# Whitening kernel: output stage rebuilt on 64-row block-diagonal matmuls with double-buffered PSUM, whole-image stores, whole-piece covariance, and a smaller shift sample

A Trainium2 kernel in raw Bass, reviewed for correctness before it was run.

## The reference

~~~python
import numpy as np
import jax
import jax.numpy as jnp
def _softmax(x, axis=-1):
    return jax.nn.softmax(x, axis=axis)
def _gelu(x):
    return jax.nn.gelu(x, approximate=True)
def _silu(x):
    return jax.nn.silu(x)
def _sigmoid(x):
    return jax.nn.sigmoid(x)
def _layernorm(x, axis=-1, eps=1e-05):
    m = jnp.mean(x, axis=axis, keepdims=True)
    v = jnp.var(x, axis=axis, keepdims=True)
    return (x - m) / jnp.sqrt(v + eps)
def _scatter_add(tgt, idx, src, axis=0):
    return tgt.at[idx].add(src)
def _segment_sum(src, seg, n):
    return jax.ops.segment_sum(src, seg, n)
kernel_name = 'mk_conv_seq_d1_conv_nchw512_r2_243efe'
def setup_inputs(seed: int=0):
    np.random.seed(seed)
    _w = jnp.asarray
    def _rec_inputs():
        import jax
        import jax.numpy as jnp
        _gk = jax.random.key(seed)
        x = -9.26e-05 + 0.9999 * jax.random.normal(jax.random.fold_in(_gk, 1), (32, 256, 48, 48), jnp.float32)
        return x
    x = _rec_inputs()
    def _L0_conv_setup():
        import jax, jax.numpy as jnp
        import numpy as np
        G = 32
        EPS = 1e-05
        N_ITER = 10
        def isqrt_newton_schulz(A, num_iters):
            B, dim, _ = A.shape
            normA = jnp.linalg.norm(A.reshape(B, -1), axis=1)[:, None, None]
            Y = A / normA
            I = jnp.eye(dim, dtype=A.dtype)[None]
            Z = jnp.broadcast_to(I, A.shape)
            for _ in range(num_iters):
                T = 0.5 * (3.0 * I - Z @ Y)
                Y = Y @ T
                Z = T @ Z
            return Z / jnp.sqrt(normA)
        key = jax.random.key(seed)
        kx, kw, kb = jax.random.split(key, 3)
        x = jax.random.normal(kx, (32, 256, 48, 48), dtype=jnp.float32)
        weight1 = jnp.eye(G, dtype=jnp.float32)[None] + 0.01 * jax.random.normal(kw, (1, G, G), dtype=jnp.float32)
        bias1 = 0.01 * jax.random.normal(kb, (1, G, 1), dtype=jnp.float32)
        return {'x': x, 'weight1': weight1, 'bias1': bias1}
    _L0_conv_all = _L0_conv_setup()
    _L0_conv_in = {k: v for k, v in _L0_conv_all.items() if k in ('weight1', 'bias1')}
    del _L0_conv_all
    return {'x': x, 'L0_conv_weight1': _L0_conv_in['weight1'], 'L0_conv_bias1': _L0_conv_in['bias1']}
def reference(x, L0_conv_weight1, L0_conv_bias1):
    import jax
    import jax.numpy as jnp
    def _L0_conv_ref(x, weight1, bias1):
        import jax, jax.numpy as jnp
        import numpy as np
        G = 32
        EPS = 1e-05
        N_ITER = 10
        def isqrt_newton_schulz(A, num_iters):
            B, dim, _ = A.shape
            normA = jnp.linalg.norm(A.reshape(B, -1), axis=1)[:, None, None]
            Y = A / normA
            I = jnp.eye(dim, dtype=A.dtype)[None]
            Z = jnp.broadcast_to(I, A.shape)
            for _ in range(num_iters):
                T = 0.5 * (3.0 * I - Z @ Y)
                Y = Y @ T
                Z = T @ Z
            return Z / jnp.sqrt(normA)
        N, C, H, W = x.shape
        x1 = x.reshape(N, C // G, G, H, W).transpose(0, 2, 1, 3, 4).reshape(N, G, -1)
        mean = x1.mean(-1, keepdims=True)
        xc = x1 - mean
        M = xc.shape[2]
        cov = xc @ xc.transpose(0, 2, 1) / M + EPS * jnp.eye(G, dtype=x.dtype)
        decorr = isqrt_newton_schulz(cov, N_ITER)
        y = weight1 @ decorr @ xc + bias1
        return y.reshape(N, G, C // G, H, W).transpose(0, 2, 1, 3, 4).reshape(N, C, H, W)
    def _gn(v, G=32, eps=1e-05):
        B_, C_, H_, W_ = v.shape
        g = v.reshape(B_, G, C_ // G, H_, W_)
        m = jnp.mean(g, axis=(2, 3, 4), keepdims=True)
        s = jnp.var(g, axis=(2, 3, 4), keepdims=True)
        return ((g - m) / jnp.sqrt(s + eps)).reshape(v.shape)
    def _ln_c(v, eps=1e-06):
        m = jnp.mean(v, axis=1, keepdims=True)
        s = jnp.var(v, axis=1, keepdims=True)
        return (v - m) / jnp.sqrt(s + eps)
    def _ln_t(v, eps=1e-05):
        m = jnp.mean(v, axis=-1, keepdims=True)
        s = jnp.var(v, axis=-1, keepdims=True)
        return (v - m) / jnp.sqrt(s + eps)
    def _to_tokens(v):
        B_, C_, H_, W_ = v.shape
        return v.reshape(B_, C_, H_ * W_).transpose(0, 2, 1)
    def _from_tokens(t, like):
        B_, C_, H_, W_ = like.shape
        return t.transpose(0, 2, 1).reshape(B_, C_, H_, W_)
    x = _L0_conv_ref(x, L0_conv_weight1, L0_conv_bias1)
    return x
_drawn_inputs = setup_inputs
def setup_inputs(seed=0):
    import zlib
    import numpy as np
    out = dict(_drawn_inputs(seed))
    spreads = {}
    factors = {'L0_conv_bias1': 5.583}
    for name, (base, spread) in spreads.items():
        noise = np.random.default_rng([zlib.crc32(name.encode()), seed]).standard_normal(out[name].shape)
        drawn = base * np.exp(spread * noise) if base else spread * noise
        out[name] = jnp.asarray(drawn.astype(out[name].dtype))
    for name, factor in factors.items():
        out[name] = (out[name] * factor).astype(out[name].dtype)
    return out
~~~

## The kernel before

This version passed the check below.

~~~python
from contextlib import ExitStack
import concourse.bass as bass
from concourse import mybir
FP32 = mybir.dt.float32
FP32R = mybir.dt.float32r
ALU = mybir.AluOpType
ACT = mybir.ActivationFunctionType
AX = mybir.AxisListType
IMAGES, CHANNELS, PIXELS = 32, 256, 48 * 48
G = 32
P = 128
BLOCKS = P // G
HALVES = CHANNELS // P
SAMPLES = CHANNELS // G * PIXELS
EPS = 1e-5
NEWTON = 10
PAIR = 2
PAIRS = IMAGES // PAIR
SLOTS = 8
PERIOD = SLOTS // PAIR
Q = PAIR * G
SHIFT_PIXELS = PIXELS // 2
PIECES = 3
PIECE = PIXELS // PIECES
IMAGE_PIECES = HALVES * PIECES
TILES = PIECE // G
TILE = G + 4
SHIFT_AT = 1
CENTRE_PARTS = 2
CENTRES = HALVES * CENTRE_PARTS
FILL = 2
BANK = 512
STRIPS = 4
SECTION = PIXELS // STRIPS
STRIP = SECTION // PIECES
GATHER, NORM, NEXT_0 = 0, 1, 2
FOLD = NEXT_0 + 1 + 2 * (NEWTON - 1)
SPREAD = FOLD + 1
STEPS = SPREAD + 1
ASIDE = NEXT_0 + 8
EXTRA = [int(ASIDE <= t < ASIDE + 4) for t in range(STEPS)]
DVE_OPS = [m + e for m, e in zip([4, 5] + [1] * (STEPS - 3) + [2], EXTRA)]
DVE_TOTAL = sum(DVE_OPS)
PLACES = [1, 2] + list(range(4, STEPS + 2))
FLAT = PAIR * IMAGE_PIECES
STEP_AT = {place: t for t, place in enumerate(PLACES)}
assert PLACES[-1] == 2 * FLAT
def works(*places):
    return [[(w[0], *map(int, w[1:].split("."))) for w in place.split()] for place in places]
BULK = works("", "T1.0", "T1.1", "", "T1.2", "T1.3 T1.4",
             "T1.5", "T1.6", "T1.7", "T1.8", "T1.9 E0", "T1.10",
             "T1.11 T2.0", "T2.1", "T2.2", "T2.3", "T2.4", "T2.5",
             "T2.6", "T2.7", "T2.8", "T2.9", "E1", "T2.10 T2.11")
CENTRE_AT = (1, 2, 3, 4)
FILL_SCALAR = {(0, 0): [(2, "sum")], (0, 1): [(2, (0, 1))], (0, 2): [(2, (2, 3))], (0, 3): [(3, "sum")],
               (1, 0): [(3, (0,))], (1, 1): [(3, (1,))], (1, 2): [(3, (2,))], (1, 3): [(3, (3,))],
               (1, 4): [(4, "sum")], (1, 5): [(4, (0, 1))], (1, 6): [(4, (2,))], (1, 7): [(4, (3,)), (5, "sum")],
               (1, 10): [(5, (0, 1))], (1, 11): [(5, (2, 3))]}
FILL_SHIFT = {(0, 2): 1, (0, 7): 2, (1, 0): 3, (1, 5): 4, (1, 10): 5}
C_COV, C_REST, C_OUTER, C_NORM = 0, G, G + 4, 2 * G + 4
C_PRODUCT, C_NEXT, C_SPREAD, C_OFFSET = 0, G, 2 * Q, 0
def dve_after(step):
    return sum(DVE_OPS[:step + 1])
def dve_needed(step):
    return dve_after(step - 1) - EXTRA[step - 1]
def whiten(nc, x, weight, bias, out):
    x_v = x.rearrange("n (h p) a b -> n p h (a b)", h=HALVES)
    out_v = out.rearrange("n (h b p) (j a) w -> n h j p b (a w)", h=HALVES, b=STRIPS, j=STRIPS)
    ctx = ExitStack()
    with ctx:
        def sb(name, shape, dt=FP32):
            return ctx.enter_context(nc.sbuf_tensor(name, shape, dt))
        def pb(name, shape):
            return ctx.enter_context(nc.psum_tensor(name, shape, FP32))
        def sem(name):
            return ctx.enter_context(nc.semaphore(name))
        xs = [sb(f"image{i}", [P, HALVES, PIXELS]) for i in range(SLOTS)]
        xt = [sb(f"transposed{i}", [P, TILES, TILE]) for i in range(IMAGE_PIECES)]
        junk = sb("junk", [P, SHIFT_PIXELS], mybir.dt.bfloat16)
        eye = sb("eye", [P, P])
        eye_col = sb("eye_col", [P, G])
        mean_col = sb("mean_col", [P, G])
        shift_mat = sb("shift_mat", [P, P])
        blocks = sb("blocks", [P, BLOCKS, G])
        pick = sb("pick", [Q, PAIR, BLOCKS, G])
        eps_eye = sb("eps_eye", [Q, G])
        eye15 = sb("eye15", [Q, G])
        w_nat = sb("w_nat", [P, G])
        w_t = sb("w_t", [P, G])
        b_col = sb("b_col", [P, 1])
        shift_sum = sb("shift_sum", [P, 2])
        shift = sb("shift", [P, 2])
        stats = sb("stats", [P, 2, PAIR, G + 1])
        d_col = sb("d_col", [Q, 1])
        d_mask = sb("d_mask", [Q, PAIR])
        outer = sb("outer", [Q, G])
        cov = sb("cov", [Q, G])
        cov_sq = sb("cov_sq", [Q, G])
        col_all = sb("col", [P, 11])
        col = col_all[0:Q, :]
        yz = sb("yz", [Q, 2, G])
        t_mat = sb("t_mat", [Q, G])
        folded = sb("folded", [Q, BLOCKS, G])
        apply_w = sb("apply_w", [P, 2, PAIR, G])
        y_bias = sb("y_bias", [P, 2, PAIR])
        credits = sb("credits", [P, 24])
        ROW, ROOT, RECIP, TWICE, HALF_RN, HALF_ROOT, RECIP2, QUOTIENT, RSQ = (col[:, i:i + 1] for i in range(9))
        cov_ps = pb("cov_ps", [P, 2, BANK])
        y_ps = pb("y_ps", [P, STRIPS, BANK])
        chain_ps = pb("chain_ps", [P, BANK])
        shift_ps = pb("shift_ps", [P, BANK])
        consts_in = sem("consts_in")
        first_in = sem("first_in")
        loaded = [[sem(f"loaded{i}_{h}") for h in range(HALVES)] for i in range(SLOTS)]
        stored = [[sem(f"stored{i}_{h}") for h in range(HALVES)] for i in range(SLOTS)]
        eye_ready = sem("eye_ready")
        setup_pool = sem("setup_pool")
        setup_dve = sem("setup_dve")
        shift_mat_ready = sem("shift_mat_ready")
        consts_ready = sem("consts_ready")
        summed = sem("summed")
        shift_ready = sem("shift_ready")
        shift_copied = sem("shift_copied")
        centred = sem("centred")
        transposed = sem("transposed")
        cov_done = sem("cov_done")
        cov_read = sem("cov_read")
        chain_pe = sem("chain_pe")
        chain_dve = sem("chain_dve")
        chain_act = sem("chain_act")
        y_done = sem("y_done")
        y_read = sem("y_read")
        block = ctx.enter_context(nc.Block())
        def exists(r, c):
            return not isinstance(r, int) or 0 <= c < PAIRS
        def image(r, c, i):
            return PAIR * PERIOD * r + PAIR * c + i
        def slot_of(c, i):
            return PAIR * (c % PERIOD) + i
        def later(c, i, d):
            return c + (i + d) // PAIR, (i + d) % PAIR
        def filling(r, c):
            return isinstance(r, int) and c < FILL
        def places(r, c):
            for f in range(FLAT):
                for m in range(2):
                    if f == 0 and m == 0:
                        t, pair = STEP_AT[2 * FLAT], c - 2
                    else:
                        t, pair = STEP_AT.get(2 * f + m), c - 1
                    yield f, m, t if exists(r, pair) else None, pair
        def output_at(c, f):
            pair, flat = (c - 2, f - 1) if f else (c - 3, FLAT - 1)
            return pair, flat // IMAGE_PIECES, flat % IMAGE_PIECES
        def phases(eng, phase):
            for c in range(PAIRS + 3):
                phase(0, c)
        @block.sync
        def _(sp):
            for n in range(SLOTS):
                for h in range(HALVES):
                    a = 0
                    if n == h == 0:
                        a = SHIFT_PIXELS
                        sp.dma_start(xs[n][:, h, 0:a], x_v[n, :, h, 0:a]).then_inc(first_in, 16)
                    sp.dma_start(xs[n][:, h, a:], x_v[n, :, h, a:]).then_inc(loaded[n][h], 16)
                if n == PAIR - 1:
                    for b in range(BLOCKS):
                        sp.dma_start(w_nat[G * b:G * (b + 1), :], weight[0]).then_inc(consts_in, 16)
                        sp.dma_start(b_col[G * b:G * (b + 1), :], bias[0]).then_inc(consts_in, 16)
            def store(n, h, q, strip):
                sp.wait_ge(y_read, IMAGE_PIECES * n + PIECES * h + q + 1 + 2)
                slot = xs[n % SLOTS][:, h, :].rearrange("p (b s) -> p b s", b=STRIPS)
                for j in range(STRIPS):
                    rows = slice(P // STRIPS * j, P // STRIPS * (j + 1))
                    sp.dma_start(out_v[n, h, j, :, :, strip], slot[rows, :, strip]).then_inc(stored[n % SLOTS][h], 16)
            def load_next(n, h):
                sp.wait_ge(stored[n % SLOTS][h], 16 * STRIPS * (n // SLOTS) + 16 * STRIPS)
                sp.dma_start(xs[n % SLOTS][:, h, :], x_v[n + SLOTS, :, h, :]).then_inc(loaded[n % SLOTS][h], 16)
            for n in range(IMAGES):
                for h in range(HALVES):
                    if n == IMAGES - 1:
                        for q in range(PIECES):
                            store(n, h, q, slice(STRIP * q, STRIP * (q + 1)))
                    else:
                        store(n, h, PIECES - 1, slice(0, SECTION))
                    before = HALVES * n + h - 1
                    if 0 <= before and before // HALVES + SLOTS < IMAGES:
                        load_next(before // HALVES, before % HALVES)
            for n in range(SLOTS):
                for h in range(HALVES):
                    stores = IMAGES // SLOTS + (PIECES - 1 if n == SLOTS - 1 else 0)
                    sp.wait_ge(stored[n][h], 16 * STRIPS * stores)
        @block.gpsimd
        def _(pool):
            nc.gpsimd.memset(eye[:], 0.0).then_inc(setup_pool, 1)
            pool.wait_ge(setup_pool, 1)
            nc.gpsimd.affine_select(out=eye[:], in_=eye[:], compare_op=ALU.not_equal, fill=1.0, base=0,
                                    pattern=[[-1, P]], channel_multiplier=1).then_inc(eye_ready, 1)
        @block.scalar
        def _(act):
            def sum_shift(r, c, i):
                n = image(r, c, i)
                if isinstance(n, int) and n == 0:
                    act.wait_ge(first_in, 16)
                else:
                    act.wait_ge(loaded[slot_of(c, i)][0], 16 * (r + c // PERIOD) + 16)
                nc.scalar.activation(junk[:], xs[slot_of(c, i)][:, 0, 0:SHIFT_PIXELS], ACT.Identity,
                                     accum_out=shift_sum[:, i:i + 1]).then_inc(summed, 1)
            def centre(r, c, i, k):
                n = image(r, c, i)
                h, o = k // CENTRE_PARTS, k % CENTRE_PARTS * (PIXELS // CENTRE_PARTS)
                if k == 0:
                    act.wait_ge(shift_ready, n + 1)
                    nc.scalar.copy(shift[:, i:i + 1], shift_ps[:, 0:1]).then_inc(shift_copied, 1)
                    act.wait_ge(shift_copied, n + 1 + 1)
                part = xs[slot_of(c, i)][:, h, o:o + PIXELS // CENTRE_PARTS]
                if not (isinstance(n, int) and n == k == 0):
                    act.wait_ge(loaded[slot_of(c, i)][h], 16 * (r + c // PERIOD) + 16)
                nc.scalar.activation(part, part, ACT.Identity, bias=shift[:, i:i + 1]).then_inc(centred, 1)
            def output(r, c, i, q):
                m = IMAGE_PIECES * image(r, c, i) + q
                if i == 0 and q == 0:
                    act.wait_ge(chain_dve, DVE_TOTAL * (PERIOD * r + c) + DVE_TOTAL)
                act.wait_ge(y_done, m + 1)
                slot = xs[slot_of(c, i)][:, q // PIECES, :].rearrange("p (b s) -> p b s", b=STRIPS)
                strip = slice(STRIP * (q % PIECES), STRIP * (q % PIECES + 1))
                nc.scalar.activation(slot[:, :, strip], y_ps[:, :, 0:STRIP], ACT.Identity,
                                     bias=y_bias[:, c % 2, i:i + 1]).then_inc(y_read, 1)
            def root(r, c, half):
                s = PERIOD * r + c
                if half:
                    act.wait_ge(chain_dve, DVE_TOTAL * s + dve_after(NORM))
                    nc.scalar.activation(HALF_ROOT, HALF_RN, ACT.Sqrt, scale=0.5).then_inc(chain_act, 1)
                else:
                    act.wait_ge(chain_pe, STEPS * s + NORM + 1)
                    nc.scalar.activation(ROOT, chain_ps[0:Q, C_NORM:C_NORM + 1], ACT.Sqrt).then_inc(chain_act, 1)
            def phase(r, c):
                for f in range(FLAT):
                    i, q = f // IMAGE_PIECES, f % IMAGE_PIECES
                    if f in (1, 2) and exists(r, c - 1):
                        root(r, c - 1, f == 2)
                    done = output_at(c, f)
                    if exists(r, done[0]):
                        output(r, *done)
                    ahead = later(c, i, 2)
                    if filling(r, c):
                        for n, what in FILL_SCALAR.get((c, f), []):
                            if what == "sum":
                                sum_shift(0, n // PAIR, n % PAIR)
                            else:
                                for k in what:
                                    centre(0, n // PAIR, n % PAIR, k)
                    elif exists(r, ahead[0]):
                        if q == 0:
                            sum_shift(r, *ahead)
                        for k, at in enumerate(CENTRE_AT):
                            if q == at:
                                centre(r, *ahead, k)
            for i in range(PAIR):
                sum_shift(0, 0, i)
                for k in range(CENTRES):
                    centre(0, 0, i, k)
            phases(act, phase)
        @block.vector
        def _(dve):
            done = [0]
            def then(ins):
                done[0] += 1
                ins.then_inc(setup_dve, 1)
                dve.wait_ge(setup_dve, done[0])
            dve.wait_ge(eye_ready, 1)
            for b in range(BLOCKS):
                rows = slice(G * b, G * (b + 1))
                then(nc.vector.tensor_copy(eye_col[rows, :], eye[rows, rows]))
            for b in range(BLOCKS):
                then(nc.vector.tensor_scalar(shift_mat[:, G * b:G * (b + 1)], eye_col[:],
                                             -1.0 / (BLOCKS * SHIFT_PIXELS), None, ALU.mult))
            ahead = [shift_copied, shift_mat_ready] + [cov_read, y_read] * 2 + [cov_done] * IMAGE_PIECES
            for i, free in enumerate(ahead):
                nc.vector.memset(credits[:, i:i + 1], 0.0).then_inc(free, 1)
            for padded in (col_all, blocks):
                then(nc.vector.memset(padded[:], 0.0))
            for b in range(BLOCKS):
                then(nc.vector.memset(blocks[G * b:G * (b + 1), b, :], 1.0))
            for tiles in xt:
                then(nc.vector.memset(tiles[:, :, G:G + 1], 1.0))
            def transpose(r, c, i, k):
                q, part = k // 2, k % 2
                h, o = q // PIECES, q % PIECES
                a = PIECE // 2 * part
                of_half = PIECE * o + a
                if of_half % (PIXELS // CENTRE_PARTS) == 0:
                    dve.wait_ge(centred, CENTRES * image(r, c, i) + CENTRE_PARTS * h + of_half // (PIXELS // CENTRE_PARTS) + 1)
                if part == 0:
                    dve.wait_ge(cov_done, IMAGE_PIECES * image(r, c, i) + q + 1)
                dst = xt[q][:, TILES // 2 * part:TILES // 2 * (part + 1), 0:G]
                nc.vector.transpose(dst, xs[slot_of(c, i)][:, h, of_half:of_half + PIECE // 2]).then_inc(transposed, 1)
            def covariance_out(r, c, i):
                n = image(r, c, i)
                dve.wait_ge(cov_done, IMAGE_PIECES * (n + 1) + IMAGE_PIECES)
                nc.vector.tensor_copy(stats[:, c % 2, i, :], cov_ps[:, i, 0:G + 1]).then_inc(cov_read, 1)
            def chain(r, c, t):
                s = PERIOD * r + c
                at = [dve_after(t - 1) if t else 0]
                dve.wait_ge(chain_pe, STEPS * s + t + 1)
                def link(ins):
                    at[0] += 1
                    ins.then_inc(chain_dve, 1)
                    dve.wait_ge(chain_dve, DVE_TOTAL * s + at[0])
                product = chain_ps[0:Q, C_PRODUCT:C_PRODUCT + G]
                following = chain_ps[0:Q, C_NEXT:C_NEXT + 2 * G].rearrange("p (m g) -> p m g", m=2)
                if t == GATHER:
                    link(nc.vector.tensor_copy(d_col[:], chain_ps[0:Q, C_REST:C_REST + 1]))
                    link(nc.vector.scalar_tensor_tensor(out=outer[:], in0=chain_ps[0:Q, C_OUTER:C_OUTER + G],
                                                        scalar=d_col[:, 0:1], in1=eps_eye[:],
                                                        op0=ALU.mult, op1=ALU.subtract))
                    link(nc.vector.scalar_tensor_tensor(out=cov[:], in0=chain_ps[0:Q, C_COV:C_COV + G], scalar=1.0,
                                                        in1=outer[:], op0=ALU.mult, op1=ALU.subtract))
                    link(nc.vector.scalar_tensor_tensor(out=cov_sq[:], in0=cov[:], scalar=1.0, in1=cov[:],
                                                        op0=ALU.mult, op1=ALU.mult, accum_out=ROW))
                elif t == NORM:
                    dve.wait_ge(chain_act, 2 * s + 1)
                    link(nc.vector.reciprocal(RECIP, ROOT))
                    link(nc.vector.scalar_tensor_tensor(out=TWICE, in0=chain_ps[0:Q, C_NORM:C_NORM + 1], scalar=RECIP,
                                                        in1=ROOT, op0=ALU.mult, op1=ALU.add))
                    link(nc.vector.reciprocal(HALF_RN, TWICE))
                    link(nc.vector.tensor_scalar(yz[:, 0, :], cov[:], HALF_RN, 2.0, ALU.mult, ALU.mult))
                    link(nc.vector.scalar_tensor_tensor(
                        out=yz[:, 1, :], in0=yz[:, 0, :], scalar=-0.5, in1=eye15[:], op0=ALU.mult, op1=ALU.add))
                elif t == NEXT_0:
                    link(nc.vector.tensor_copy(yz[:, 0, :], following[:, 0, :]))
                elif t < FOLD and (t - NEXT_0) % 2 == 1:
                    link(nc.vector.scalar_tensor_tensor(out=t_mat[:], in0=product, scalar=-0.5, in1=eye15[:],
                                                        op0=ALU.mult, op1=ALU.add))
                elif t < FOLD:
                    first = 1 if t == FOLD - 1 else 0
                    link(nc.vector.tensor_copy(yz[:, first:2], following[:, first:2]))
                elif t == FOLD:
                    link(nc.vector.tensor_scalar(
                        folded[:], chain_ps[0:Q, C_PRODUCT:C_PRODUCT + G].unsqueeze(1).to_broadcast([Q, BLOCKS, G]),
                        RSQ, None, ALU.mult))
                else:
                    if exists(r, c - 2):
                        dve.wait_ge(y_read, IMAGE_PIECES * image(r, c - 1, 0) + 2)
                    spread = chain_ps[:, C_SPREAD:C_SPREAD + PAIR * G].rearrange("p (i g) -> p i g", i=PAIR)
                    link(nc.vector.tensor_copy(apply_w[:, c % 2], spread))
                    link(nc.vector.tensor_scalar(y_bias[:, c % 2, :], chain_ps[:, C_OFFSET:C_OFFSET + PAIR], -1.0,
                                                 b_col[:, 0:1], ALU.mult, ALU.add))
                if t == ASIDE:
                    link(nc.vector.tensor_scalar(d_mask[:], blocks[0:Q, 0:PAIR, 0], d_col[:, 0:1], None, ALU.mult))
                elif t == ASIDE + 1:
                    dve.wait_ge(chain_act, 2 * s + 2)
                    link(nc.vector.reciprocal(RECIP2, HALF_ROOT))
                elif t == ASIDE + 2:
                    link(nc.vector.tensor_scalar(QUOTIENT, RECIP2, HALF_RN, 0.5, ALU.mult, ALU.mult))
                elif t == ASIDE + 3:
                    link(nc.vector.tensor_tensor(RSQ, QUOTIENT, HALF_ROOT, ALU.add))
            def phase(r, c):
                for f, m, t, pair in places(r, c):
                    if t is not None:
                        chain(r, pair, t)
                    for kind, n, *what in BULK[2 * f + m]:
                        target = later(c, 0, n)
                        if not exists(r, target[0]):
                            continue
                        if kind == "E":
                            covariance_out(r, *target)
                        else:
                            transpose(r, *target, *what)
            for k in range(2 * IMAGE_PIECES):
                transpose(0, 0, 0, k)
            then(nc.vector.tensor_scalar(mean_col[:], eye_col[:], 1.0 / SAMPLES, None, ALU.mult))
            then(nc.vector.tensor_scalar(eps_eye[:], eye_col[0:Q, :], EPS, None, ALU.mult))
            for b in range(BLOCKS):
                for i in range(PAIR):
                    then(nc.vector.tensor_copy(pick[:, i, b, :], eye[0:Q, G * i:G * (i + 1)]))
            then(nc.vector.tensor_scalar(eye15[:], eye_col[0:Q, :], 1.5, None, ALU.mult))
            dve.wait_ge(consts_in, 16 * 2 * BLOCKS)
            then(nc.vector.transpose(w_t[:], w_nat[:]))
            nc.vector.memset(credits[:, len(ahead):len(ahead) + 1], 0.0).then_inc(consts_ready, 1)
            phases(dve, phase)
        @block.tensor
        def _(pe):
            def shift_of(r, c, i):
                n = image(r, c, i)
                pe.wait_ge(summed, n + 1)
                pe.wait_ge(shift_copied, n + 1)
                nc.tensor.matmul(shift_ps[:, 0:1], shift_mat[:], shift_sum[:, i:i + 1],
                                 start=True, stop=True).then_inc(shift_ready, 1)
            def chain(r, c, t):
                s = PERIOD * r + c
                if t == GATHER:
                    pe.wait_ge(cov_read, PAIR * s + PAIR + 2)
                    if exists(r, c - 1):
                        pe.wait_ge(chain_dve, DVE_TOTAL * s)
                    for i in range(PAIR):
                        rows = slice(G * i, G * (i + 1))
                        sums = stats[:, c % 2, i, :]
                        nc.tensor.matmul(chain_ps[rows, C_COV:C_COV + G + 1], mean_col[:], sums, start=True, stop=True)
                        ins = nc.tensor.matmul(chain_ps[rows, C_OUTER:C_OUTER + G], sums[:, G:G + 1].to_broadcast([P, G]),
                                               mean_col[:], start=True, stop=True)
                    ins.then_inc(chain_pe, 1)
                    return
                pe.wait_ge(chain_dve, DVE_TOTAL * s + dve_needed(t))
                if t == NORM:
                    ins = nc.tensor.matmul(chain_ps[0:Q, C_NORM:C_NORM + 1], blocks[:, 0:PAIR, :].rearrange("p b g -> p (b g)"),
                                           col_all[:, 0:1], start=True, stop=True)
                elif t <= FOLD:
                    for i in range(PAIR):
                        rows = slice(G * i, G * (i + 1))
                        y, z, factor = yz[rows, 0, :], yz[rows, 1, :], t_mat[rows, :]
                        if t == NEXT_0:
                            ins = nc.tensor.matmul(chain_ps[rows, C_NEXT:C_NEXT + G], y, z, start=True, stop=True)
                        elif t == FOLD:
                            ins = nc.tensor.matmul(chain_ps[rows, C_PRODUCT:C_PRODUCT + G], z, w_t[rows, :], start=True, stop=True)
                        elif (t - NEXT_0) % 2 == 1:
                            ins = nc.tensor.matmul(chain_ps[rows, C_PRODUCT:C_PRODUCT + G], z, y, start=True, stop=True)
                        elif t == FOLD - 1:
                            ins = nc.tensor.matmul(chain_ps[rows, C_NEXT + G:C_NEXT + 2 * G], factor, z, start=True, stop=True)
                        else:
                            ins = nc.tensor.matmul(chain_ps[rows, C_NEXT:C_NEXT + 2 * G], factor,
                                                   yz[rows].rearrange("p m g -> p (m g)"), start=True, stop=True)
                else:
                    for i in range(PAIR):
                        at = C_SPREAD + G * i
                        nc.tensor.matmul(chain_ps[:, at:at + G], pick[:, i, :, :].rearrange("p b g -> p (b g)"),
                                         folded[:, 0, :], start=True, stop=True)
                    ins = nc.tensor.matmul(chain_ps[:, C_OFFSET:C_OFFSET + PAIR],
                                           folded[:].rearrange("p b g -> p (b g)"), d_mask[:],
                                           start=True, stop=True)
                ins.then_inc(chain_pe, 1)
            def covariance(r, c, i, q, part):
                n = image(r, c, i)
                if q == 0 and part == 0:
                    pe.wait_ge(cov_read, n + 1)
                pe.wait_ge(transposed, 2 * (IMAGE_PIECES * n + q) + 1 + part)
                for t in range(TILES // 2 * part, TILES // 2 * (part + 1)):
                    rows = slice(G * (t % BLOCKS), G * (t % BLOCKS + 1))
                    ins = nc.tensor.matmul(cov_ps[rows, i, 0:G + 1], xt[q][:, t, 0:G], xt[q][:, t, 0:G + 1],
                                           start=q == 0 and t < BLOCKS, stop=q == IMAGE_PIECES - 1 and t >= TILES - BLOCKS)
                if part == 1:
                    ins.then_inc(cov_done, 1)
            def output(r, c, i, q):
                if i == 0 and q == 0:
                    pe.wait_ge(chain_dve, DVE_TOTAL * (PERIOD * r + c) + DVE_TOTAL)
                pe.wait_ge(y_read, IMAGE_PIECES * image(r, c, i) + q + 2)
                h = q // PIECES
                for j in range(STRIPS):
                    a = SECTION * j + STRIP * (q % PIECES)
                    for b in range(STRIPS):
                        rows = slice(G * b, G * (b + 1))
                        ins = nc.tensor.matmul(y_ps[G * j:G * (j + 1), b, 0:STRIP], apply_w[rows, c % 2, i, :],
                                               xs[slot_of(c, i)][rows, h, a:a + STRIP], start=True, stop=True)
                ins.then_inc(y_done, 1)
            def phase(r, c):
                for f, m, t, pair in places(r, c):
                    i, q = f // IMAGE_PIECES, f % IMAGE_PIECES
                    if exists(r, c):
                        covariance(r, c, i, q, m)
                    if m == 0 and filling(r, c) and (c, f) in FILL_SHIFT:
                        shift_of(0, FILL_SHIFT[c, f] // PAIR, FILL_SHIFT[c, f] % PAIR)
                    done = output_at(c, f)
                    if m == 1 and exists(r, done[0]):
                        output(r, *done)
                    if (c, f, m) == (1, 0, 0):
                        pe.wait_ge(consts_ready, 1)
                    if t is not None:
                        chain(r, pair, t)
                    ahead = later(c, i, 2)
                    if m == 1 and q == SHIFT_AT and exists(r, ahead[0]) and not filling(r, c):
                        shift_of(r, *ahead)
            pe.wait_ge(shift_mat_ready, 1)
            shift_of(0, 0, 0)
            phases(pe, phase)
def kernel(x, L0_conv_weight1, L0_conv_bias1):
    import numpy as np
    import concourse.bacc as bacc
    from concourse.bass_utils import run_bass_kernel_spmd
    nc = bacc.Bacc("TRN2", target_bir_lowering=False, num_devices=1)
    arrays = {"x": np.ascontiguousarray(x), "weight1": np.ascontiguousarray(L0_conv_weight1),
              "bias1": np.ascontiguousarray(L0_conv_bias1)}
    ins = [nc.dram_tensor(name, a.shape, mybir.dt.from_np(a.dtype), kind="ExternalInput").ap()
           for name, a in arrays.items()]
    out = nc.dram_tensor("y", arrays["x"].shape, FP32, kind="ExternalOutput").ap()
    whiten(nc, *ins, out)
    return run_bass_kernel_spmd(nc, [arrays], core_ids=[0]).results[0]["y"]
~~~

## The change

The output matmuls now contract 64 rows against a block-diagonal pair of 32x32 whitening matrices. The matrices are built by multiplying the spread result by a `parity` mask. Each step covers 384 pixels of both halves, the four PSUM banks of `y_ps` alternate between two steps, and a short filler pass keeps the PE busy; the second half comes out with its 64-row halves swapped, which the store undoes. Stores move whole images in fewer DMAs and reloads are issued for a whole image at a time, covariance is issued one full piece at a time, and the per-image shift is estimated from an eighth of the pixels of the first half so that its sum costs less ScalarE time.

~~~diff
--- before.py
+++ after.py
@@ -18,9 +18,9 @@
 PAIRS = IMAGES // PAIR
 SLOTS = 8
 PERIOD = SLOTS // PAIR
 Q = PAIR * G
-SHIFT_PIXELS = PIXELS // 2
+SHIFT_PIXELS = PIXELS // 8
 PIECES = 3
 PIECE = PIXELS // PIECES
 IMAGE_PIECES = HALVES * PIECES
 TILES = PIECE // G
@@ -29,11 +29,8 @@
 CENTRE_PARTS = 2
 CENTRES = HALVES * CENTRE_PARTS
 FILL = 2
 BANK = 512
-STRIPS = 4
-SECTION = PIXELS // STRIPS
-STRIP = SECTION // PIECES
 GATHER, NORM, NEXT_0 = 0, 1, 2
 FOLD = NEXT_0 + 1 + 2 * (NEWTON - 1)
 SPREAD = FOLD + 1
 STEPS = SPREAD + 1
@@ -42,8 +39,11 @@
 DVE_OPS = [m + e for m, e in zip([4, 5] + [1] * (STEPS - 3) + [2], EXTRA)]
 DVE_TOTAL = sum(DVE_OPS)
 PLACES = [1, 2] + list(range(4, STEPS + 2))
 FLAT = PAIR * IMAGE_PIECES
+HALF = P // 2
+STRIP = PIXELS // IMAGE_PIECES
+FILLER = 192
 STEP_AT = {place: t for t, place in enumerate(PLACES)}
 assert PLACES[-1] == 2 * FLAT
 def works(*places):
     return [[(w[0], *map(int, w[1:].split("."))) for w in place.split()] for place in places]
@@ -64,9 +64,9 @@
 def dve_needed(step):
     return dve_after(step - 1) - EXTRA[step - 1]
 def whiten(nc, x, weight, bias, out):
     x_v = x.rearrange("n (h p) a b -> n p h (a b)", h=HALVES)
-    out_v = out.rearrange("n (h b p) (j a) w -> n h j p b (a w)", h=HALVES, b=STRIPS, j=STRIPS)
+    out_v = out.rearrange("n (h p) a b -> n p h (a b)", h=HALVES)
     ctx = ExitStack()
     with ctx:
         def sb(name, shape, dt=FP32):
             return ctx.enter_context(nc.sbuf_tensor(name, shape, dt))
@@ -100,14 +100,15 @@
         col = col_all[0:Q, :]
         yz = sb("yz", [Q, 2, G])
         t_mat = sb("t_mat", [Q, G])
         folded = sb("folded", [Q, BLOCKS, G])
-        apply_w = sb("apply_w", [P, 2, PAIR, G])
+        apply_w = sb("apply_w", [P, 2, PAIR, 2, G])
+        parity = sb("parity", [P, 2, G])
         y_bias = sb("y_bias", [P, 2, PAIR])
         credits = sb("credits", [P, 24])
         ROW, ROOT, RECIP, TWICE, HALF_RN, HALF_ROOT, RECIP2, QUOTIENT, RSQ = (col[:, i:i + 1] for i in range(9))
         cov_ps = pb("cov_ps", [P, 2, BANK])
-        y_ps = pb("y_ps", [P, STRIPS, BANK])
+        y_ps = pb("y_ps", [P, 2, HALVES, BANK])
         chain_ps = pb("chain_ps", [P, BANK])
         shift_ps = pb("shift_ps", [P, BANK])
         consts_in = sem("consts_in")
         first_in = sem("first_in")
@@ -167,31 +168,31 @@
                 if n == PAIR - 1:
                     for b in range(BLOCKS):
                         sp.dma_start(w_nat[G * b:G * (b + 1), :], weight[0]).then_inc(consts_in, 16)
                         sp.dma_start(b_col[G * b:G * (b + 1), :], bias[0]).then_inc(consts_in, 16)
-            def store(n, h, q, strip):
-                sp.wait_ge(y_read, IMAGE_PIECES * n + PIECES * h + q + 1 + 2)
-                slot = xs[n % SLOTS][:, h, :].rearrange("p (b s) -> p b s", b=STRIPS)
-                for j in range(STRIPS):
-                    rows = slice(P // STRIPS * j, P // STRIPS * (j + 1))
-                    sp.dma_start(out_v[n, h, j, :, :, strip], slot[rows, :, strip]).then_inc(stored[n % SLOTS][h], 16)
-            def load_next(n, h):
-                sp.wait_ge(stored[n % SLOTS][h], 16 * STRIPS * (n // SLOTS) + 16 * STRIPS)
-                sp.dma_start(xs[n % SLOTS][:, h, :], x_v[n + SLOTS, :, h, :]).then_inc(loaded[n % SLOTS][h], 16)
+            def store(n, pieces):
+                sp.wait_ge(y_read, IMAGE_PIECES * n + pieces.stop + 2)
+                cols = slice(STRIP * pieces.start, STRIP * pieces.stop)
+                slot = xs[n % SLOTS]
+                sp.dma_start(out_v[n, :, 0, cols], slot[:, 0, cols]).then_inc(stored[n % SLOTS][0], 16)
+                for rows, channels in ((slice(0, HALF), slice(HALF, P)), (slice(HALF, P), slice(0, HALF))):
+                    sp.dma_start(out_v[n, channels, 1, cols], slot[rows, 1, cols]).then_inc(stored[n % SLOTS][1], 16)
+            def load_next(n):
+                for h in range(HALVES):
+                    sp.wait_ge(stored[n % SLOTS][h], 16 * (1 + h) * (n // SLOTS + 1))
+                    sp.dma_start(xs[n % SLOTS][:, h, :], x_v[n + SLOTS, :, h, :]).then_inc(loaded[n % SLOTS][h], 16)
             for n in range(IMAGES):
-                for h in range(HALVES):
-                    if n == IMAGES - 1:
-                        for q in range(PIECES):
-                            store(n, h, q, slice(STRIP * q, STRIP * (q + 1)))
-                    else:
-                        store(n, h, PIECES - 1, slice(0, SECTION))
-                    before = HALVES * n + h - 1
-                    if 0 <= before and before // HALVES + SLOTS < IMAGES:
-                        load_next(before // HALVES, before % HALVES)
+                if n == IMAGES - 1:
+                    for q in range(0, IMAGE_PIECES, 2):
+                        store(n, slice(q, q + 2))
+                else:
+                    store(n, slice(0, IMAGE_PIECES))
+                if 0 < n <= IMAGES - SLOTS:
+                    load_next(n - 1)
             for n in range(SLOTS):
                 for h in range(HALVES):
-                    stores = IMAGES // SLOTS + (PIECES - 1 if n == SLOTS - 1 else 0)
-                    sp.wait_ge(stored[n][h], 16 * STRIPS * stores)
+                    stores = IMAGES // SLOTS + (IMAGE_PIECES // 2 - 1 if n == SLOTS - 1 else 0)
+                    sp.wait_ge(stored[n][h], 16 * (1 + h) * stores)
         @block.gpsimd
         def _(pool):
             nc.gpsimd.memset(eye[:], 0.0).then_inc(setup_pool, 1)
             pool.wait_ge(setup_pool, 1)
@@ -222,12 +223,10 @@
                 m = IMAGE_PIECES * image(r, c, i) + q
                 if i == 0 and q == 0:
                     act.wait_ge(chain_dve, DVE_TOTAL * (PERIOD * r + c) + DVE_TOTAL)
                 act.wait_ge(y_done, m + 1)
-                slot = xs[slot_of(c, i)][:, q // PIECES, :].rearrange("p (b s) -> p b s", b=STRIPS)
-                strip = slice(STRIP * (q % PIECES), STRIP * (q % PIECES + 1))
-                nc.scalar.activation(slot[:, :, strip], y_ps[:, :, 0:STRIP], ACT.Identity,
-                                     bias=y_bias[:, c % 2, i:i + 1]).then_inc(y_read, 1)
+                nc.scalar.activation(xs[slot_of(c, i)][:, :, STRIP * q:STRIP * (q + 1)], y_ps[:, q % 2, :, 0:STRIP],
+                                     ACT.Identity, bias=y_bias[:, c % 2, i:i + 1]).then_inc(y_read, 1)
             def root(r, c, half):
                 s = PERIOD * r + c
                 if half:
                     act.wait_ge(chain_dve, DVE_TOTAL * s + dve_after(NORM))
@@ -343,9 +342,10 @@
                 else:
                     if exists(r, c - 2):
                         dve.wait_ge(y_read, IMAGE_PIECES * image(r, c - 1, 0) + 2)
                     spread = chain_ps[:, C_SPREAD:C_SPREAD + PAIR * G].rearrange("p (i g) -> p i g", i=PAIR)
-                    link(nc.vector.tensor_copy(apply_w[:, c % 2], spread))
+                    link(nc.vector.tensor_tensor(apply_w[:, c % 2], spread.unsqueeze(2).to_broadcast([P, PAIR, 2, G]),
+                                                 parity[:].unsqueeze(1).to_broadcast([P, PAIR, 2, G]), ALU.mult))
                     link(nc.vector.tensor_scalar(y_bias[:, c % 2, :], chain_ps[:, C_OFFSET:C_OFFSET + PAIR], -1.0,
                                                  b_col[:, 0:1], ALU.mult, ALU.add))
                 if t == ASIDE:
                     link(nc.vector.tensor_scalar(d_mask[:], blocks[0:Q, 0:PAIR, 0], d_col[:, 0:1], None, ALU.mult))
@@ -369,8 +369,9 @@
                         else:
                             transpose(r, *target, *what)
             for k in range(2 * IMAGE_PIECES):
                 transpose(0, 0, 0, k)
+            then(nc.vector.tensor_tensor(parity[:], blocks[:, 0:2, :], blocks[:, 2:4, :], ALU.add))
             then(nc.vector.tensor_scalar(mean_col[:], eye_col[:], 1.0 / SAMPLES, None, ALU.mult))
             then(nc.vector.tensor_scalar(eps_eye[:], eye_col[0:Q, :], EPS, None, ALU.mult))
             for b in range(BLOCKS):
                 for i in range(PAIR):
@@ -429,36 +430,35 @@
                     ins = nc.tensor.matmul(chain_ps[:, C_OFFSET:C_OFFSET + PAIR],
                                            folded[:].rearrange("p b g -> p (b g)"), d_mask[:],
                                            start=True, stop=True)
                 ins.then_inc(chain_pe, 1)
-            def covariance(r, c, i, q, part):
+            def covariance(r, c, i, q):
                 n = image(r, c, i)
-                if q == 0 and part == 0:
+                if q == 0:
                     pe.wait_ge(cov_read, n + 1)
-                pe.wait_ge(transposed, 2 * (IMAGE_PIECES * n + q) + 1 + part)
-                for t in range(TILES // 2 * part, TILES // 2 * (part + 1)):
+                pe.wait_ge(transposed, 2 * (IMAGE_PIECES * n + q) + 2)
+                for t in range(TILES):
                     rows = slice(G * (t % BLOCKS), G * (t % BLOCKS + 1))
                     ins = nc.tensor.matmul(cov_ps[rows, i, 0:G + 1], xt[q][:, t, 0:G], xt[q][:, t, 0:G + 1],
                                            start=q == 0 and t < BLOCKS, stop=q == IMAGE_PIECES - 1 and t >= TILES - BLOCKS)
-                if part == 1:
-                    ins.then_inc(cov_done, 1)
+                ins.then_inc(cov_done, 1)
             def output(r, c, i, q):
                 if i == 0 and q == 0:
                     pe.wait_ge(chain_dve, DVE_TOTAL * (PERIOD * r + c) + DVE_TOTAL)
-                pe.wait_ge(y_read, IMAGE_PIECES * image(r, c, i) + q + 2)
-                h = q // PIECES
-                for j in range(STRIPS):
-                    a = SECTION * j + STRIP * (q % PIECES)
-                    for b in range(STRIPS):
-                        rows = slice(G * b, G * (b + 1))
-                        ins = nc.tensor.matmul(y_ps[G * j:G * (j + 1), b, 0:STRIP], apply_w[rows, c % 2, i, :],
-                                               xs[slot_of(c, i)][rows, h, a:a + STRIP], start=True, stop=True)
+                pe.wait_ge(y_read, IMAGE_PIECES * image(r, c, i) + q + 1)
+                for cols in (slice(0, FILLER), slice(0, STRIP)):
+                    for row in range(2):
+                        for col in range(2):
+                            rows, out_rows = slice(HALF * row, HALF * (row + 1)), slice(HALF * col, HALF * (col + 1))
+                            h = row ^ col
+                            ins = nc.tensor.matmul(y_ps[out_rows, q % 2, h, 0:cols.stop], apply_w[rows, c % 2, i].rearrange("p k g -> p (k g)"),
+                                                   xs[slot_of(c, i)][rows, h, STRIP * q:STRIP * q + cols.stop], start=True, stop=True)
                 ins.then_inc(y_done, 1)
             def phase(r, c):
                 for f, m, t, pair in places(r, c):
                     i, q = f // IMAGE_PIECES, f % IMAGE_PIECES
-                    if exists(r, c):
-                        covariance(r, c, i, q, m)
+                    if m == 0 and exists(r, c):
+                        covariance(r, c, i, q)
                     if m == 0 and filling(r, c) and (c, f) in FILL_SHIFT:
                         shift_of(0, FILL_SHIFT[c, f] // PAIR, FILL_SHIFT[c, f] % PAIR)
                     done = output_at(c, f)
                     if m == 1 and exists(r, done[0]):
~~~

## The check

The check is the build for the chip, then a run in the instruction-level simulator with its race detector on. The run must end, and the outputs must be finite and agree with the reference within bounds. The ways it can end:

A. it passes
B. a data race: two accesses to the same memory (SBUF, PSUM or DRAM) that nothing orders, a PSUM bank conflict among them
C. a semaphore race: a wait that different increments can meet, or an increment or clear that is not ordered with a wait and can change what the wait sees
D. deadlock or hang: instructions wait on each other for ever, whether the build finds the cycle, the simulator stops, or the run times out
E. NaN or inf turns up in an output or on the way
F. wrong values: finite, but they differ from the reference by more than the check allows
G. a read of memory that was never written or still holds another tile's data, or an access out of bounds
H. the build refuses the kernel: no space, an operand or instruction that the hardware rules do not allow, or a check of the builder such as low-precision accumulation
I. the chip stops the program with an error

## The review, before the run

**Image 0 load against its first centring (least trust).** `SHIFT_PIXELS` falls from 1152 to 288, and it also sets how the very first load is split.
- SP loads `xs[0][:, 0, 0:288]` on `first_in`, then `xs[0][:, 0, 288:2304]` on `loaded[0][0]`.
- ACT runs `sum_shift(0, 0, 0)` after `act.wait_ge(first_in, 16)` and reads columns 0:288. That is correct.
- `centre(0, 0, 0, 0)` then takes `part = xs[...][:, h, o:o + PIXELS // CENTRE_PARTS]`, which is columns 0:1152, and rewrites it in place.
- Its load wait is skipped by `if not (isinstance(n, int) and n == k == 0)`. That exemption held only while the first DMA carried exactly `PIXELS // CENTRE_PARTS` = 1152 columns.
- Columns 288:1152 now belong to the second DMA, and ACT does not wait on `loaded[0][0]` until k = 1.

No other chain closes the gap. `shift_ready` comes from PE, which waits on `shift_mat_ready`, `summed` and `shift_copied`. These trace back to DVE setup and `first_in`, never to `loaded[0][0]`. So ACT reads and writes 864 columns on 128 partitions with no order against the DMA writing them.

Timing does not hide it. The second DMA moves about 1 MB, roughly 3 µs of transfer behind the first. ACT needs only a 288-element sum, one tiny matmul and a one-column copy before it starts. It may read never-written bytes, or the DMA may overwrite centred values. A race detector should report this early in the run.

**`y_ps` reuse.** PE waits `y_read >= 6n + q + 1`. With two credits this means activation m-2 has finished. Six pieces is even, so `q % 2` follows m. Both DVE credits precede `chain_dve`, which PE and ACT wait on first. Safe.

**Output algebra.** `parity[p, k]` is 1 where block(p) % 2 == k, so each 64x64 weight is block-diagonal. With `h = row ^ col`, half 1 lands swapped, and the two half-1 store DMAs swap it back. Bias repeats every 32 rows, so the swap does not affect it. Safe.

**PSUM.** The banks are 2 + 4 + 1 + 1 = 8, and N = 384 fits a bank. Within each `y_ps` bank a given quadrant is written from one row tile only. The filler is fully overwritten by a later `start=True` matmul on the in-order PE. Safe.

**Store and load counts.** Half 0 gains 16 and half 1 gains 32 per store call, matching `16 * (1 + h) * (n // SLOTS + 1)`. Slot 7 sees 3 + 3 = 6 calls, matching `IMAGES // SLOTS + 2`. `load_next` runs for 0..23. Safe.

**Deadlock.** In phase c at f = 0, ACT needs image 2c+2 loaded. That load follows the store of image 2c-5, whose last output ACT issues just before in the same f. The f = 6 case is the same one image later. This may stall but has no cycle.

**Covariance at m = 0.** Image 2c's transposes all fall in phase c-1. Image 2c+1's fall at places 1 to 12, while PE needs them from place 12 (T1.0 and T1.1 only) to 22. E0 at place 10 and E1 at place 22 need PE work at the same places, which PE issues before its chain step. No cycle.

**DVE.** SPREAD still has two links, so `DVE_TOTAL` holds. The new `tensor_tensor` has one PSUM input and three free dims. `parity` is ordered by `then`. Reuse of `apply_w` is still guarded by the `y_read` wait.

**Numerics and space.** The shift is scaled by the same constant, and the residual mean is corrected in GATHER. SBUF use drops slightly because `junk` shrinks.

Chances: A 5, B 76, C 2, D 2, E 5, F 2, G 5, H 2, I 1.

Forecast: B.

## The result

The version failed with a data race.

~~~text
RaceCondition: Single-core race (core 0)
READ(image0) without proper synchronization with prior op WRITE(image0) that updates loaded0_0 to 16, but this READ only waited on loaded0_0 >= 0. The prior op is SDMA packets on HWDGE queue of SP (qSPDynamicHW) engines 0,1,2,3,4,5,6,7,8,9,10,11,12,13,14,15 (#1 on engine 0).
Prior Instruction I-53 :  SP DMACopy out=[dt.float32@image0_set+288:[[4608, 128], [1, 2016]]] in=[dt.float32@x_set+288:[[2304, 128], [1, 2016]]] queue=qSPDynamicHW mode=Copy oob_is_err=True cce_op=AluOpType.bypass single_packet=False ant_dge_precooked=True  update:S[loaded0_0]+=16
Current Instruction I-339 : ACT Activation wait:S[shift_copied]>=2 out=[dt.float32@image0_set:[[4608, 128], [1, 1152]]] in=[dt.float32@image0_set:[[4608, 128], [1, 1152]], dt.float32@shift_set:[[2, 128], [1, 1]], 1, 0] func=ActivationFunctionType.Identity  update:S[centred]++1
~~~

## The repair

A later version passed the same check. Against the failing version:

~~~diff
--- before.py
+++ after.py
@@ -162,7 +162,7 @@
                 for h in range(HALVES):
                     a = 0
                     if n == h == 0:
-                        a = SHIFT_PIXELS
+                        a = PIXELS // CENTRE_PARTS
                         sp.dma_start(xs[n][:, h, 0:a], x_v[n, :, h, 0:a]).then_inc(first_in, 16)
                     sp.dma_start(xs[n][:, h, a:], x_v[n, :, h, a:]).then_inc(loaded[n][h], 16)
                 if n == PAIR - 1:
~~~

## Why

**The fault.** One constant served two purposes, and its new value suits only one of them. `SHIFT_PIXELS = PIXELS // 8` makes it 288 where it had been 1152. It sets how many columns `sum_shift` adds up. It also sets where SP splits the first load of image 0, through `a = SHIFT_PIXELS`.

After the change SP issues two DMAs for half 0 of image 0:
- Columns 0:288 increment `first_in`.
- Columns 288:2304 increment `loaded[0][0]`. This is I-53 in the message: it starts at `image0_set+288` and has 2016 columns per partition.

ACT then runs `sum_shift(0, 0, 0)`. It waits on `first_in` and reads columns 0:288, which is correct.

Next comes `centre(0, 0, 0, 0)`. It copies the shift and waits on `shift_copied` for n + 1 + 1 = 2, the wait shown on I-339. It then rewrites columns 0:1152 in place, the `[1, 1152]` pattern in the message. The load wait is skipped there by `if not (isinstance(n, int) and n == k == 0):`.

That exemption was sound while the first DMA carried `PIXELS // CENTRE_PARTS` = 1152 columns, because `first_in` then covered the whole first part. With 288 columns it leaves 1152 − 288 = 864 columns per partition with no order between I-53's write and ACT's access.

**Why nothing else orders it.** ACT reaches I-339 through `shift_ready` from PE. PE waited on `shift_mat_ready`, `summed` and `shift_copied`. Those lead back to the setup on GpSimd and DVE and to `first_in`, never to `loaded[0][0]`. The detector therefore says the read "only waited on loaded0_0 >= 0". ACT's first wait on that semaphore comes at k = 1, after the access. Only image 0 is exempt; every other image waits at k = 0.

**The repair.** The single changed line, `a = PIXELS // CENTRE_PARTS`, ties the split to the span that the first centring touches. The first DMA again carries columns 0:1152. ACT has already waited for it in `sum_shift`, so the skipped wait is no longer needed. Part k = 1, columns 1152:2304, still waits on `loaded[0][0]`. This restores a real order and so cures the fault; it does not merely silence the check. `SHIFT_PIXELS` stays 288, so the smaller sample is kept, although the first sum now waits for a larger first DMA.

**What has nothing to do with it.** The repair touches no other line, and the repaired version passed. The 64-row output matmuls, `parity`, the alternating `y_ps` banks, the filler pass, the swapped half-1 stores, the store and load counts and the whole-piece covariance therefore neither caused this failure nor fail this check themselves.

Another cure would drop the exemption, so that k = 0 also waits on `loaded[0][0]`; that is not run. It would delay the first centring until all of half 0 has landed.

**Not settled.** The message shows missing order. It does not show whether the bytes had landed when ACT read them in the simulated run, nor what the output would have been.

## On a chip

It could do harm on a chip: ACT could centre columns that have not landed, or the DMA could land afterwards and put uncentred values back over centred ones, which would corrupt image 0. The Trainium skill's "DMA: Bandwidth & Descriptors" says that only the full completion count shows the data has landed, and the code has no wait on `loaded[0][0]` before the access. Whether the timing would expose it on a given run is not shown.

## The review in hindsight

The review named the fault and the letter. The deciding step was to follow the changed constant to its second use, the DMA split, and set it against the span `centre` touches: "That exemption held only while the first DMA carried exactly `PIXELS // CENTRE_PARTS` = 1152 columns." It then closed the other route by tracing `shift_ready` back through PE and finding no wait on `loaded[0][0]`. The tool's offset of 288, its 2016 and 1152 columns and the missing wait all match.

One sentence claims more than was shown: "Timing does not hide it." ACT needs more than the sum, the matmul and the copy listed there. PE's matmul also waits on `shift_mat_ready`, which comes after GpSimd's `memset` and `affine_select` and a chain of waited DVE setup instructions. No run shows which side finishes first. The forecast did not need the claim, since the detector objects to missing order.

## What to carry to other kernels

When a constant changes, list every use of it, and look for waits that are left out because two spans happened to be equal. Where a load is split over two semaphores, write down which columns each one covers and compare them with the columns each later instruction touches, in-place writes included. Define a DMA split to cover the whole span touched by every instruction that runs without the later wait, not by another parameter that has the same value today.
